# A change to a kernel

A Trainium2 kernel in Tile. Each change is traced through the code before it is run; then its result is given, and at the end why.

## The inputs

From the reference program:

~~~python
kernel_name = 'mk_perceiver_d2_seqx_r4_9baca3'
~~~

The reference program's inputs, by name, type and shape:

~~~text
x: float32 [1, 128, 256]
ctx_1024: float32 [1, 12544, 256]
mask_BxSxS2_bf1: bool [1, 128, 12544]
L0_xattn_Wq: float32 [256, 256]
L0_xattn_Wkv: float32 [256, 512]
L0_xattn_Wo: float32 [256, 256]
L0_attn_Wq: float32 [256, 768]
L0_attn_Wk: float32 [256, 768]
L0_attn_Wv: float32 [256, 1536]
L0_attn_Wg: float32 [256, 1536]
L0_attn_Wo: float32 [1536, 256]
L0_attn_conv_q: float32 [768, 4]
L0_attn_conv_k: float32 [768, 4]
L0_attn_conv_v: float32 [1536, 4]
L0_attn_Wgk: float32 [256, 12]
L0_attn_Wb: float32 [256, 12]
L0_attn_b_b: float32 [12]
L0_attn_A_log: float32 [12]
L0_attn_dt_bias: float32 [12]
L0_attn_g_norm_weight: float32 [128]
L0_ffn_router_w: float32 [8, 256]
L0_ffn_router_b: float32 [8]
L0_ffn_expert_w: float32 [8, 256, 256]
L0_ffn_expert_b: float32 [8, 256]
L1_xattn_Wq: float32 [256, 256]
L1_xattn_bq: float32 [256]
L1_xattn_Wk: float32 [256, 256]
L1_xattn_bk: float32 [256]
L1_xattn_Wv: float32 [256, 256]
L1_xattn_bv: float32 [256]
L1_attn_Wqkv: float32 [768, 256]
L1_attn_Wout: float32 [256, 256]
L1_attn_Wgate: float32 [256, 256]
L1_attn_bgate: float32 [256]
L1_attn_decay_param: float32 [16]
L1_ffn_Wg: float32 [256, 8]
L1_ffn_bg: float32 [8]
L1_ffn_We: float32 [8, 256, 256]
L1_ffn_be: float32 [8, 256]
~~~

## The kernel

This version passes the check below. Parts that the changes do not touch are left out, as marked.

~~~python
from contextlib import ExitStack
from itertools import chain
import numpy as np
import concourse.bass as bass
import concourse.tile as tile
from concourse import mybir
from concourse._compat import with_exitstack
from concourse.masks import make_identity
F32 = mybir.dt.float32
BF16 = mybir.dt.bfloat16
I32 = mybir.dt.int32
AF = mybir.ActivationFunctionType
ALU = mybir.AluOpType
AX = mybir.AxisListType
PSUM = bass.MemoryType.PSUM
PE = mybir.EngineType.PE
S = 128
D = 256
KC = D // 128
M = 12544
BLOCKS = [(r, min(512, M - r)) for r in range(0, M, 512)]
NB = len(BLOCKS)
EARLY = 18
NH = 12
DK, DV = 64, 128
NE = 8
BIG = 1e30
LIMIT = 1e15
LEVELS = (1, 2, 4, 8, 16, 32, 64)
ROW = {}
# ... lines 31 to 34 left out
):
    ROW[_name] = slice(_at, _at + _n)
    _at += _n
NROW = _at
COL_BQ, COL_BK, COL_BGATE, COL_DECAY, COL_CONV = 0, 8, 10, 12, 14
NCOL = COL_CONV + 24 * 4
def perceiver_kernel(tc: tile.TileContext, a: dict, out: bass.AP):
    nc = tc.nc
    with tc.tile_pool(name="top", bufs=1) as top:
        y = top.tile([S, D], F32, name="y_out")
        bad = top.tile([1, 1], I32, name="bad")
        network(tc, a, y, bad)
        again = nc.values_load(
            bad, min_val=0, max_val=1, skip_runtime_bounds_check_because="the result of a comparison"
        )
        with tc.If(again > 0):
            network(tc, a, y, None)
        nc.sync.dma_start(out, y)
@with_exitstack
def network(ctx: ExitStack, tc: tile.TileContext, a: dict, y_out, bad):
    nc = tc.nc
    const = ctx.enter_context(tc.tile_pool(name="const", bufs=1))
    act = ctx.enter_context(tc.tile_pool(name="act", bufs=2))
    small = ctx.enter_context(tc.tile_pool(name="small", bufs=3))
    ring = ctx.enter_context(tc.tile_pool(name="ring", bufs=4))
    ctxp = ctx.enter_context(tc.tile_pool(name="ctx", bufs=1))
    def weights(src, cols):
        t = ring.tile([128, 1536], F32, tag="w", name="w")
        n = src.shape[0] // 128
        v = t[:, : n * cols].rearrange("p (k n) -> p k n", k=n)
        nc.sync.dma_start(v, src.rearrange("(k p) n -> p k n", p=128))
        return v
    x = act.tile([S, D], F32, tag="x", name="x_in")
    nc.sync.dma_start(x, a["x"])
    row = const.tile([128, NROW], F32, name="row")
    nc.gpsimd.dma_start(row, a["row"].partition_broadcast(128))
    col = const.tile([128, NCOL], F32, name="col")
    nc.gpsimd.dma_start(col, a["col"])
    ident = const.tile([128, 128], F32, name="ident")
    make_identity(nc, ident)
    eps = const.tile([128, 2], F32, name="eps")
    nc.gpsimd.memset(eps[:, 0:1], 1e-5)
    nc.gpsimd.memset(eps[:, 1:2], 1e-6)
    places = [
        ctxp.tile([128, n // 128 * 272], F32, tag=f"ctx{b}", name=f"ctx{b}")
        for b, n in enumerate([BLOCKS[0][1]] + [n for _, n in BLOCKS])
    ]
    ctx_blocks = [
        places[b + 1][:, : KC * n].rearrange("p (k n) -> p k n", k=KC) for b, (_, n) in enumerate(BLOCKS)
    ]
# ... lines 85 to 87 left out
    ]
    def load_ctx(b):
        r, n = BLOCKS[b]
        nc.sync.dma_start(
            ctx_blocks[b], a["ctxT"][:, r : r + n].rearrange("(k p) n -> p k n", p=128)
        )
    def rsqrt(dst, src, bias, scale=1.0):
        nc.scalar.activation(dst, src, AF.Ln, bias=bias, scale=scale)
        nc.scalar.activation(dst, dst, AF.Exp, scale=-0.5)
    def layernorm(x, psum, tag):
        stats = small.tile([S, 6], F32, tag="ln_stats", name="ln_stats")
        nc.vector.bn_stats(stats, x)
        mv = small.tile([S, 2], F32, tag="ln_mv", name="ln_mv")
        nc.vector.bn_aggr(mv, stats)
        rstd = small.tile([S, 1], F32, tag="ln_rstd", name="ln_rstd")
        rsqrt(rstd, mv[:, 1:2], eps[:S, 0:1])
        h = act.tile([S, D], F32, tag="h", name="h", bufs=1)
        nc.vector.tensor_scalar(h, x, mv[:, 0:1], rstd, ALU.subtract, ALU.mult)
        hT = act.tile([128, KC, S], F32, tag="hT", name="hT", bufs=1)
        pt = psum.tile([128, 512], F32, tag=tag, name="ln_pt")
        for k in range(KC):
            nc.tensor.transpose(pt[:, k * S : (k + 1) * S], h[:, k * 128 : (k + 1) * 128], ident)
        nc.vector.tensor_copy(hT.rearrange("p k s -> p (k s)"), pt[:, : KC * S])
        return hT
    def xattn0(x, ahead):
        H, DH = 4, 64
        with (
            tc.tile_pool(name="x0_w", bufs=1) as wp,
            tc.tile_pool(name="x0_kv", bufs=2) as kvp,
            tc.tile_pool(name="x0_p", bufs=6) as pp,
            tc.tile_pool(name="x0_s", bufs=2) as sp,
            tc.tile_pool(name="x0_sc", bufs=2, space=PSUM) as ps_sc,
            tc.tile_pool(name="x0_mm", bufs=3, space=PSUM) as ps_mm,
            tc.tile_pool(name="x0_ot", bufs=1, space=PSUM) as ps_ot,
            tc.manual_schedule(engines={PE}),
        ):
            wkv = wp.tile([128, KC, 2 * D], F32, name="wkv")
            nc.sync.dma_start(wkv, a["L0_xattn_Wkv"].rearrange("(k p) n -> p k n", p=128))
            load_ctx(0)
            wq = wp.tile([128, KC, D], F32, name="wq")
            nc.sync.dma_start(wq, a["L0_xattn_Wq"].rearrange("(k p) n -> p k n", p=128))
            load_ctx(1)
            o = wp.tile([S, H, DH], F32, name="o")
            nc.gpsimd.memset(o, 0.0)
            l = wp.tile([S, H], F32, name="l")
            nc.gpsimd.memset(l, 0.0)
            m_old = sp.tile([S, H], F32, tag="m", name="m_init")
            nc.gpsimd.memset(m_old, -BIG)
            kTs, vs, pend, ots = {}, {}, {}, {}
            def keys(b, m):
                n = BLOCKS[b][1]
                if m == 0:
                    kTs[b] = kvp.tile([128, 2, 512], F32, tag="kT", name="kT")[:, :, :n]
                pk = ps_mm.tile([128, 512], F32, tag="mm", name="pk")
                for k in range(KC):
                    nc.tensor.matmul(
                        pk[:, :n], wkv[:, k, m * 128 : (m + 1) * 128], ctx_blocks[b][:, k, :],
                        start=(k == 0), stop=(k == KC - 1),
                    )
                nc.scalar.copy(kTs[b][:, m, :], pk[:, :n])
            def values(b, c0):
                if c0 == 0:
                    vs[b] = kvp.tile([128, 4, D], F32, tag="v", name="v")
                pv = ps_mm.tile([128, 2, D], F32, tag="mm", name="pv")
                for c in range(2):
                    rows = slice((c0 + c) * 128, (c0 + c + 1) * 128)
                    for k in range(KC):
                        nc.tensor.matmul(
                            pv[:, c, :], ctx_blocks[b][:, k, rows], wkv[:, k, D:],
                            start=(k == 0), stop=(k == KC - 1),
                        )
                nc.vector.tensor_copy(vs[b][:, c0 : c0 + 2, :], pv)
            def scores(b, m_old):
                r, n = BLOCKS[b]
                msk = sp.tile([S, 512], mybir.dt.uint8, tag="msk", name="msk", bufs=3)[:, :n]
                nc.sync.dma_start(msk, a["mask"][:, r : r + n])
                mb = sp.tile([S, 512], F32, tag="mb", name="mb")[:, :n]
                nc.gpsimd.tensor_scalar(mb, msk, BIG, BIG, ALU.mult, ALU.subtract)
                m_new = sp.tile([S, H], F32, tag="m", name="m_new")
                nm = sp.tile([S, H], F32, tag="nm", name="nm")
                rs = sp.tile([S, H], F32, tag="rs", name="rs")
                kT = kTs.pop(b)
                ps = []
                for m in range(2):
                    sc = ps_sc.tile([S, 2, 512], F32, tag="sc", name="sc")
                    for q in range(2):
                        rows = slice(q * DH, (q + 1) * DH)
                        nc.tensor.matmul(
                            sc[:, q, :n], qT[rows, m, :], kT[rows, m, :], start=True, stop=True
                        )
                    for q in range(2):
                        h = 2 * m + q
                        p = pp.tile([S, 512], F32, tag="p", name="p")[:, :n]
                        nc.vector.tensor_tensor_reduce(
                            out=p, in0=sc[:, q, :n], in1=mb, scale=1.0, scalar=m_old[:, h : h + 1],
                            op0=ALU.add, op1=ALU.max, accum_out=m_new[:, h : h + 1],
                        )
                        ps.append(p)
                nc.vector.tensor_scalar_mul(nm, m_new, -1.0)
                for h, p in enumerate(ps):
                    nc.scalar.activation(
                        p, p, AF.Exp, bias=nm[:, h : h + 1], accum_out=rs[:, h : h + 1]
                    )
                corr = sp.tile([S, H], F32, tag="corr", name="corr", bufs=4)
                nc.vector.tensor_add(corr, m_old, nm)
                nc.scalar.activation(corr, corr, AF.Exp)
                nc.vector.tensor_mul(l, l, corr)
                nc.vector.tensor_add(l, l, rs)
                pend[b] = (ps, [], corr)
                return m_new
            def turn(b, h):
                nch = BLOCKS[b][1] // 128
                p = pend[b][0][h]
                pt = ps_mm.tile([128, 4, S], F32, tag="mm", name="pt")
                for c in range(nch):
                    nc.tensor.transpose(pt[:, c, :], p[:, c * 128 : (c + 1) * 128], ident)
                pT = pp.tile([128, 4, S], F32, tag="pT", name="pT", bufs=4)
                if h % 2 == 0:
                    nc.vector.tensor_copy(pT[:, :nch, :], pt[:, :nch, :])
                else:
                    nc.scalar.copy(pT[:, :nch, :], pt[:, :nch, :])
                pend[b][1].append(pT)
            def weigh(b):
                nch = BLOCKS[b][1] // 128
                v, pTs = vs.pop(b), pend[b][1]
                ot = ps_ot.tile([128, 2, S], F32, tag="ot", name="ot")
                for m in range(2):
                    for c in range(nch):
                        for q in range(2):
                            h = 2 * m + q
                            nc.tensor.matmul(
                                ot[q * DH : (q + 1) * DH, m, :], v[:, c, h * DH : (h + 1) * DH],
                                pTs[h][:, c, :], start=(c == 0), stop=(c == nch - 1),
                            )
                oT = sp.tile([128, 2, S], F32, tag="oT", name="oT")
                nc.scalar.copy(oT, ot)
                ots[b] = oT
            def gather(b):
                oT, corr = ots.pop(b), pend.pop(b)[2]
                pt = ps_mm.tile([128, 512], F32, tag="mm", name="po")
                for m in range(2):
                    nc.tensor.transpose(pt[:, m * S : (m + 1) * S], oT[:, m, :], ident)
                nc.vector.tensor_mul(o, o, corr.unsqueeze(2).to_broadcast([S, H, DH]))
                nc.vector.tensor_add(o, o, pt[:, :D].rearrange("p (h d) -> p h d", h=H))
# ... lines 232 to 234 left out
            qT = wp.tile([128, 2, S], F32, name="qT")
            for m in range(2):
                pq = ps_mm.tile([128, 512], F32, tag="mm", name="pq")
                for k in range(KC):
                    nc.tensor.matmul(
                        pq[:, :S], wq[:, k, m * 128 : (m + 1) * 128], hT[:, k, :],
                        start=(k == 0), stop=(k == KC - 1),
                    )
                nc.scalar.mul(qT[:, m, :], pq[:, :S], DH**-0.5)
            wo = wp.tile([128, KC, D], F32, name="wo")
            for b in range(NB + 1):
                if b + 2 < NB:
                    load_ctx(b + 2)
                if b < NB:
                    m_old = scores(b, m_old)
                if b in ahead:
                    ahead[b]()
                if b == 1:
                    nc.sync.dma_start(wo, a["L0_xattn_Wo"].rearrange("(k p) n -> p k n", p=128))
                mine = []
                if b + 1 < NB:
                    mine += [(keys, b + 1, 0), (keys, b + 1, 1)]
                if b < NB:
                    mine += [(values, b, c0) for c0 in range(0, BLOCKS[b][1] // 128, 2)]
                for i in range(4):
                    if i < len(mine):
                        f, *args = mine[i]
                        f(*args)
                    if i == 0 and b >= 2:
                        gather(b - 2)
                    if b >= 1:
                        turn(b - 1, i)
                if b >= 1:
                    weigh(b - 1)
            gather(NB - 1)
            nc.vector.reciprocal(l, l)
            nc.vector.tensor_mul(o, o, l.unsqueeze(2).to_broadcast([S, H, DH]))
            of = o.rearrange("p h d -> p (h d)")
            oT = wp.tile([128, KC, S], F32, name="oTs")
            pt = ps_mm.tile([128, 512], F32, tag="mm", name="pot")
            for k in range(KC):
                nc.tensor.transpose(pt[:, k * S : (k + 1) * S], of[:, k * 128 : (k + 1) * 128], ident)
            nc.vector.tensor_copy(oT.rearrange("p k s -> p (k s)"), pt[:, : KC * S])
            po = ps_mm.tile([128, 512], F32, tag="mm", name="po")
            for k in range(KC):
                nc.tensor.matmul(po[:, :D], oT[:, k, :], wo[:, k, :], start=(k == 0), stop=(k == KC - 1))
            y = act.tile([S, D], F32, tag="x", name="x_xattn0")
            nc.vector.tensor_add(y, x, po[:, :D])
            return y
    def delta_net(x, wqkv, wg, wo):
        with (
            tc.tile_pool(name="gd_c", bufs=1) as cp,
            tc.tile_pool(name="gd_big", bufs=6) as bigp,
            tc.tile_pool(name="gd_g", bufs=6) as gp,
            tc.tile_pool(name="gd_ps", bufs=6, space=PSUM) as psp,
        ):
            def big(name):
                t = bigp.tile([128, NH * 128], F32, tag="big", name=name)
                return t.rearrange("p (h n) -> p h n", h=NH)
            def bank(name):
                t = psp.tile([128, 512], F32, tag="ps", name=name)
                return t.rearrange("p (h n) -> p h n", h=4)
            def group(name, n=S):
                return gp.tile([128, 4, S + 3], F32, tag="g", name=name)[:, :, :n]
            gm = cp.tile([128, 10, 128], F32, name="gm")
            nc.sync.dma_start(gm, a["gmask"])
            m_le, m_gt, ones64 = gm[:, 7, :], gm[:, 8, :], gm[:, 9, :]
            wgb = cp.tile([128, KC, 2 * NH], F32, name="wgb")
            nc.sync.dma_start(wgb, a["L0_attn_Wgb"].rearrange("(k p) n -> p k n", p=128))
            hT = layernorm(x, psp, "ps")
            pgb = psp.tile([128, 512], F32, tag="ps", name="pgb")
            for k in range(KC):
                nc.tensor.matmul(pgb[:, : 2 * NH], hT[:, k, :], wgb[:, k, :], start=(k == 0), stop=(k == KC - 1))
            z = cp.tile([S, NH], F32, name="z")
            nc.vector.tensor_add(z, pgb[:, :NH], row[:, ROW["dt_bias"]])
            beta = cp.tile([S, NH], F32, name="beta")
            nc.vector.tensor_add(beta, pgb[:, NH : 2 * NH], row[:, ROW["b_b"]])
            ea = cp.tile([S, NH], F32, name="ea")
            nc.scalar.activation(ea, row[:, ROW["A_log"]], AF.Exp)
            y = cp.tile([S, NH], F32, name="y")
            nc.vector.scalar_tensor_tensor(y, z, -1.0, z, ALU.mult, ALU.min)
            nc.scalar.activation(y, y, AF.Exp)
            w = cp.tile([S, NH], F32, name="w")
            nc.vector.tensor_scalar_add(w, y, 2.0)
            nc.vector.reciprocal(w, w)
            nc.vector.tensor_mul(w, w, y)
            w2 = cp.tile([S, NH], F32, name="w2")
            nc.vector.tensor_mul(w2, w, w)
            ser = cp.tile([S, NH], F32, name="ser")
# ... lines 324 to 329 left out
            gk = cp.tile([S, NH], F32, name="gk")
# ... lines 331 to 470 left out
            var = cp.tile([S, NH], F32, name="var")
# ... lines 472 to 484 left out
            px = psp.tile([128, 512], F32, tag="ps", name="pout")
            for h in range(NH):
                nc.tensor.matmul(px[:, :D], oT[:, h, :], wo[h // 6][:, h % 6, :], start=(h == 0), stop=(h == NH - 1))
            y = act.tile([S, D], F32, tag="x", name="x_delta")
            nc.vector.tensor_add(y, x, px[:, :D])
            return y
    def experts(x, wr, bias_row, we, be_src, top, y=None):
        with (
            tc.tile_pool(name="moe", bufs=1) as mp,
            tc.tile_pool(name="moe_ps", bufs=2, space=PSUM) as psp,
            tc.tile_pool(name="moe_y", bufs=4, space=PSUM) as psy,
        ):
            def vec(name, n=NE):
                return mp.tile([S, n], F32, tag=name, name=name)
            be = mp.tile([NE, D], F32, name="be")
            nc.sync.dma_start(be, be_src)
            hT = layernorm(x, psp, "ps")
            pl = psp.tile([128, 512], F32, tag="ps", name="pl")
# ... lines 503 to 505 left out
            for q in range(NE // 2):
                py = psy.tile([128, 2, D], F32, tag="y", name="py")
# ... lines 508 to 549 left out
            pw = psp.tile([128, 512], F32, tag="ps", name="pw")
            nc.tensor.transpose(pw[:NE, :S], w, ident)
            wT = mp.tile([NE, S], F32, name="wT")
            nc.vector.tensor_copy(wT, pw[:NE, :S])
            pb = psp.tile([128, 512], F32, tag="ps", name="pb")
            nc.tensor.matmul(pb[:, :D], wT, be, start=True, stop=True)
            if y is None:
                y = act.tile([S, D], F32, tag="x", name="x_moe")
# ... lines 558 to 563 left out
    dram = ctx.enter_context(tc.tile_pool(name="dram", bufs=1, space=bass.MemoryType.DRAM))
    kds = [dram.tile([D, n], F32, tag=f"kd{b}", name=f"kd{b}") for b, (_, n) in enumerate(BLOCKS)]
    def keys1(b, m, kp, psp, tag):
        n = BLOCKS[b][1]
        pk = psp.tile([128, 512], F32, tag=tag, name="pk")[:, :n]
# ... lines 569 to 575 left out
        kd = kp.tile([128, 512], F32, tag="kh", name="kh")[:, :n]
        nc.scalar.activation(kd, pk, AF.Identity, bias=col[:, COL_BK + m : COL_BK + m + 1])
        nc.sync.dma_start(kds[b][m * 128 : (m + 1) * 128, :], kd)
        yield
    def values1(b, psp, tag):
# ... lines 581 to 583 left out
        for c0 in range(0, n // 128, 2):
            pv = psp.tile([128, 2, D], F32, tag=tag, name="pv")
# ... lines 586 to 595 left out
    def load1(kss, b):
        n = BLOCKS[b][1]
        src = kds[b].rearrange("(m j p d) n -> j p d m n", m=2, j=4, p=2)
        for j in range(4):
            for p in range(2):
                nc.sync.dma_start(kss[b % 3][32 * j : 32 * j + 16, :, p, :n], src[j, p])
    def weigh1(x, qs, kss, cp, sp, psp, tag, loaded):
        H, DH, G = 16, 16, 4
        with (
            tc.tile_pool(name="x1_e", bufs=2) as ep,
            tc.tile_pool(name="x1_st", bufs=3, space=PSUM) as ps_st,
        ):
            xb = cp.tile([S, D], F32, name="xb")
            nc.vector.tensor_add(xb, x, row[:S, ROW["bv"]])
            zl = cp.tile([1, 128], BF16, name="zl")
            nc.gpsimd.memset(zl, 0.0)
            zr = cp.tile([1, 512], BF16, name="zr")
            nc.gpsimd.memset(zr, 0.0)
            ot = psp.tile([128, G, S], F32, tag=tag, name="ot")
            nc.tensor.matmul(ot.rearrange("p g s -> p (g s)"), zl, zr, start=True, stop=False)
            def scores(b, c):
                e = ep.tile([128, 4, G, S], F32, tag="e", name="e")
                st = [ps_st.tile([128, 2, G, S], F32, tag="st", name="st") for _ in range(2)]
                for g in range(G):
                    for j in range(4):
                        r = slice(32 * j, 32 * j + 32)
                        nc.tensor.matmul(
                            st[j // 2][:, j % 2, g, :],
                            kss[b % 3][r, g // 2, g % 2, c * 128 : (c + 1) * 128], qs[r, g, :],
                            start=True, stop=True,
                        )
                for i in range(2):
                    nc.scalar.activation(
                        e[:, 2 * i : 2 * i + 2].rearrange("p j g s -> p (j g s)"),
                        st[i].rearrange("p j g s -> p (j g s)"), AF.Exp,
                    )
                return e
            def attend(b, c, e, last):
                v = val_blocks[b]
                for g in range(G):
                    for j in range(4):
                        nc.tensor.matmul(
                            ot[32 * j : 32 * j + DH + 1, g, :],
                            v[:, c, 8 * (g // 2) + 2 * j + g % 2, :], e[:, j, g, :],
                            start=False, stop=(last and g == G - 1),
                        )
# ... lines 642 to 654 left out
            oT = cp.tile([128, G, S], F32, name="oTs")
            nc.scalar.copy(oT, ot)
            pt = psp.tile([128, 512], F32, tag=tag, name="pt")
# ... lines 658 to 660 left out
            total = sp.tile([S, G, 4], F32, tag="total", name="total")
            nc.vector.tensor_copy(total, pt4[:, :, :, DH])
            den = sp.tile([S, G, 4], F32, tag="den", name="den")
            nc.vector.reciprocal(den, total)
            y = act.tile([S, D], F32, tag="x", name="x_xattn1")
            yh = y.rearrange("s (m j p d) -> s m p j d", m=2, j=4, p=2)
            for g in range(G):
                nc.vector.tensor_mul(
                    yh[:, g // 2, g % 2], pt4[:, g, :, :DH],
                    den[:, g].unsqueeze(2).to_broadcast([S, 4, DH]),
                )
            nc.vector.tensor_add(y, y, xb)
            return y, total
    def strips1(cp):
        kss = []
        for n in range(3):
            t = cp.tile([128, 2, 2, 512], F32, name=f"ks{n}")
            nc.gpsimd.memset(t, 1.0)
            kss.append(t)
        return kss
    def queries1(hT, dst, w, cb, psp):
        for g in range(4):
            pq = psp.tile([128, 512], F32, tag="mm", name="pq")
            for k in range(KC):
                nc.tensor.matmul(
                    pq[:, :S], w[:, k, g * 128 : (g + 1) * 128], hT[:, k, :],
                    start=(k == 0), stop=(k == KC - 1),
                )
            nc.vector.tensor_scalar(
                dst[:, g, :], pq[:, :S], col[:, cb + g : cb + g + 1], 0.25, ALU.add, ALU.mult
            )
    def against(mx, qs, cp, psp):
        mpad = cp.tile([S, 2, 2, 4, 32], F32, name="mpad")
        nc.gpsimd.memset(mpad, 0.0)
        for m in range(2):
            for p in range(2):
                nc.vector.tensor_scalar_mul(
                    mpad[:, m, p, :, 16:17], mx[:, 8 * m + p : 8 * m + p + 7 : 2].unsqueeze(2), -1.0
                )
        pm = psp.tile([128, 512], F32, tag="mm", name="pm")
        for g in range(4):
            nc.tensor.transpose(
                pm[:, g * S : (g + 1) * S],
                mpad[:, g // 2, g % 2, :, :].rearrange("p j d -> p (j d)"), ident,
            )
        nc.vector.tensor_add(qs, qs, pm.rearrange("p (g s) -> p g s", g=4))
    def xattn1_first(x, wq, kp, psp, tag, rest):
        H, G = 16, 4
        with (
            tc.tile_pool(name="x1_c", bufs=1) as cp,
            tc.tile_pool(name="x1_s", bufs=2) as sp,
        ):
            qs = cp.tile([128, G, S], F32, name="qs")
            kss = strips1(cp)
            load1(kss, 0)
            load1(kss, 1)
            with (
                tc.tile_pool(name="x1_mm", bufs=2, space=PSUM) as ps_mm,
                tc.tile_pool(name="x1_sa", bufs=2, space=PSUM) as ps_sa,
            ):
                hT = layernorm(x, ps_mm, "mm")
                queries1(hT, qs, wq, COL_BQ + G, ps_mm)
                mx = sp.tile([S, H], F32, tag="mx", name="mx")
                mxh = mx.rearrange("s (m i q p) -> s i q m p", m=2, i=2, q=2)
                sa = [ps_sa.tile([S, 2, G, 128], F32, tag="sa", name="sa") for _ in range(2)]
                for g in range(G):
                    for j in range(4):
                        r = slice(32 * j, 32 * j + 32)
                        nc.tensor.matmul(
                            sa[j // 2][:, j % 2, g, :], qs[r, g, :], kss[0][r, g // 2, g % 2, :128],
                            start=True, stop=True,
                        )
                for i in range(2):
                    nc.vector.tensor_reduce(
                        mxh[:, i], sa[i].rearrange("s q (m p) n -> s q m p n", m=2), AX.X, ALU.max
                    )
                against(mx, qs, cp, ps_mm)
            rest()
            y, total = weigh1(x, qs, kss, cp, sp, psp, tag, 2)
            ok = sp.tile([S, H], F32, tag="ok", name="ok")
            nc.vector.tensor_scalar(ok, total.rearrange("s g j -> s (g j)"), LIMIT, None, ALU.is_lt)
            least = sp.tile([S, 1], F32, tag="least", name="least")
            nc.vector.tensor_reduce(least, ok, AX.X, ALU.min)
            pf = psp.tile([128, 512], F32, tag=tag, name="pf")
            nc.tensor.transpose(pf[:1, :S], least, ident)
            all_ok = sp.tile([1, 1], F32, tag="all_ok", name="all_ok")
            nc.vector.tensor_reduce(all_ok, pf[:1, :S], AX.X, ALU.min)
            nc.vector.tensor_scalar(bad, all_ok, 0.5, None, ALU.is_lt)
            return y
    def xattn1(x, wq):
        H, DH, G = 16, 16, 4
        with (
            tc.tile_pool(name="x1_c", bufs=1) as cp,
            tc.tile_pool(name="x1_s", bufs=2) as sp,
        ):
            qz = cp.tile([128, G, S], F32, name="qz")
            qs = cp.tile([128, G, S], F32, name="qs")
            mall = cp.tile([S, H, NB], F32, name="mall")
            kss = strips1(cp)
            with (
                tc.tile_pool(name="x1_k", bufs=3) as kp,
                tc.tile_pool(name="x1_sa", bufs=3, space=PSUM) as ps_sa,
                tc.tile_pool(name="x1_mm", bufs=2, space=PSUM) as ps_mm,
            ):
                hT = layernorm(x, ps_mm, "mm")
                for n, dst in enumerate((qz, qs)):
                    queries1(hT, dst, wq[n], COL_BQ + G * n, ps_mm)
                def fetch(b):
                    n = BLOCKS[b][1]
                    kd = kp.tile([128, KC, 512], F32, tag="kd", name="kd")[:, :, :n]
                    nc.sync.dma_start(kd, kds[b].rearrange("(m p) n -> p m n", p=128))
                    return kd
                def largest(b, kd, m, p):
                    n = BLOCKS[b][1]
                    sa = [ps_sa.tile([S, 2, 512], F32, tag="sa", name="sa") for _ in range(2)]
                    for j in range(4):
                        r = slice(32 * j, 32 * j + 32)
                        nc.tensor.matmul(
                            sa[j // 2][:, j % 2, :n], qz[r, 2 * m + p, :], kd[r, m, :],
                            start=True, stop=True,
                        )
                    for i in range(2):
                        h = 8 * m + 4 * i + p
                        nc.vector.tensor_reduce(
                            mall[:, h : h + 3 : 2, b], sa[i][:, :, :n], AX.X, ALU.max
                        )
                with tc.manual_schedule(engines={PE}):
# ... lines 788 to 801 left out
                mx = sp.tile([S, H], F32, tag="mx", name="mx")
                nc.vector.tensor_reduce(mx, mall, AX.X, ALU.max)
                against(mx, qs, cp, ps_mm)
            with tc.tile_pool(name="x1_ot", bufs=2, space=PSUM) as ps_ot:
                return weigh1(x, qs, kss, cp, sp, ps_ot, "ot", 0)[0]
    def decay_attention(x, wqkv, wgo):
        with (
            tc.tile_pool(name="da", bufs=1) as dp,
            tc.tile_pool(name="da_ps", bufs=1, space=PSUM) as psp,
        ):
            ones16 = dp.tile([128, 128], F32, name="ones16")
            nc.sync.dma_start(ones16, a["ones16"])
            decay = dp.tile([128, KC], F32, name="decay")
# ... lines 815 to 818 left out
            for n in range(3):
                pq = psp.tile([128, KC, S], F32, tag=f"pq{n}", name=f"pq{n}")
# ... lines 821 to 829 left out
            for n in range(2):
                t = dp.tile([128, KC, S], F32, name=f"phi{n}")
# ... lines 832 to 836 left out
            v = dp.tile([128, KC, S], F32, name="v")
            nc.scalar.copy(v, proj[2])
            kv = dp.tile([128, KC, S], F32, name="kv")
            nc.vector.tensor_mul(kv, k_, v)
            rkv = dp.tile([128, KC, S], F32, name="rkv")
            rks = dp.tile([128, KC, S], F32, name="rks")
# ... lines 843 to 848 left out
            pd = psp.tile([128, KC, S], F32, tag="pd", name="pd")
            nc.tensor.matmul(pd, ones16, rks, start=True, stop=True)
            den = dp.tile([128, KC, S], F32, name="den")
            nc.vector.tensor_scalar_max(den, pd, 1e-6)
            nc.vector.reciprocal(den, den)
            o = dp.tile([128, KC, S], F32, name="o")
            nc.vector.tensor_mul(o, rkv, den)
            gate = dp.tile([128, KC, S], F32, name="gate")
            pg = psp.tile([128, KC, S], F32, tag="pg", name="pg")
# ... lines 858 to 870 left out
            po = psp.tile([128, 512], F32, tag="po", name="po")
            for k in range(KC):
                nc.tensor.matmul(po[:, :D], o[:, k, :], wgo[:, k, D:], start=(k == 0), stop=(k == KC - 1))
            y = act.tile([S, D], F32, tag="x", name="x_decay")
            nc.vector.tensor_add(y, x, po[:, :D])
            return y
    gd = []
    ahead = {
        4 + 2 * n: lambda name=name, c=c: gd.append(weights(a[name][:, c : c + 768], 768))
        for n, (name, c) in enumerate(
            (name, c) for name in ("L0_attn_Wqk", "L0_attn_Wv") for c in (0, 768)
        )
    }
    wr = []
    for n, r in enumerate(("L0_ffn_router_w", "L1_ffn_Wg")):
        t = const.tile([128, KC, NE], F32, name=f"wr{n}")
        nc.gpsimd.dma_start(t, a[r].rearrange("(k p) n -> p k n", p=128))
        wr.append(t)
    wk1 = const.tile([128, KC, D], F32, name="wk1")
    nc.gpsimd.dma_start(wk1, a["L1_xattn_Wk"].rearrange("(k p) n -> p k n", p=128))
    wv1 = const.tile([128, KC, D], F32, name="wv1")
    nc.gpsimd.dma_start(wv1, a["L1_xattn_Wv"].rearrange("(k p) n -> p k n", p=128))
    x = xattn0(x, ahead)
    with (
        tc.tile_pool(name="k1", bufs=3) as kp,
        tc.tile_pool(name="k1_ps", bufs=2, space=PSUM) as psp,
    ):
        def make(blocks, vals):
            for b in blocks:
                for m in range(KC):
                    for _ in keys1(b, m, kp, psp, "pk"):
                        pass
                if vals:
                    for _ in values1(b, psp, "pk"):
                        pass
        wg_d = [weights(a["L0_attn_Wg"][:, n * 512 : (n + 1) * 512], 512) for n in range(3)]
        wo_d = [weights(a["L0_attn_Wo"][n * 768 : (n + 1) * 768], D) for n in range(2)]
        x = delta_net(x, gd, wg_d, wo_d)
        we0 = [weights(a["L0_ffn_expert_w"][:, n * 512 : (n + 1) * 512], 512) for n in range(NE // 2)]
        x = experts(x, wr[0], row[:, ROW["router_b"]], we0, a["L0_ffn_expert_b"], 1)
        if bad is not None:
            make(range(4), True)
            wq1 = weights(a["L1_xattn_Wq"][:, 512:], 512)
            x = xattn1_first(x, wq1, kp, psp, "pk", lambda: make(range(4, NB), True))
        else:
            make(range(EARLY), False)
    if bad is None:
        wq1 = [weights(a["L1_xattn_Wq"][:, n * 512 : (n + 1) * 512], 512) for n in range(2)]
        x = xattn1(x, wq1)
    wda = [weights(a["L1_attn_W"][:, : 3 * D], 3 * D), weights(a["L1_attn_W"][:, 3 * D :], 2 * D)]
    x = decay_attention(x, *wda)
    we1 = [weights(a["L1_ffn_We"][:, n * 512 : (n + 1) * 512], 512) for n in range(NE // 2)]
    experts(x, wr[1], row[:, ROW["bg"]], we1, a["L1_ffn_be"], 2, y_out)
def _shape_constants():
    i = np.arange(128)[:, None]
    t = np.arange(128)[None, :]
    masks = [(t // (2 * s) == i // (2 * s)) & (t // s % 2 == 1) & (i // s % 2 == 0) for s in LEVELS]
    masks += [i <= t, i > t, i // DK == t // DK]
    gmask = np.stack(masks, axis=1).astype(np.float32)
    return gmask, (i // 16 == t // 16).astype(np.float32)
def _pairs(w):
    w = w.reshape(*w.shape[:-1], 2, 4, 2, 16)
    out = np.zeros((*w.shape[:-4], 2, 2, 4, 2, 16), w.dtype)
    for p in range(2):
        out[..., :, p, :, p, :] = w[..., :, :, p, :]
    return out.reshape(*out.shape[:-5], 512)
def _strips(w):
    w = w.reshape(*w.shape[:-1], 2, 4, 2, 16)
    out = np.zeros((*w.shape[:-4], 2, 2, 4, 2, 16), w.dtype)
    for p in range(2):
        out[..., :, p, :, 0, :] = w[..., :, :, p, :]
    return out.reshape(*out.shape[:-5], 512)
def _laid_out(i):
    i = {k: np.asarray(v) for k, v in i.items()}
    f32 = np.float32
    gmask, ones16 = _shape_constants()
    row = np.zeros(NROW, f32)
    for name, v in (
        ("b_b", i["L0_attn_b_b"]), ("A_log", i["L0_attn_A_log"]), ("dt_bias", i["L0_attn_dt_bias"]),
        ("g_norm", i["L0_attn_g_norm_weight"]), ("router_b", i["L0_ffn_router_b"]),
        ("bg", i["L1_ffn_bg"]), ("bv", i["L1_xattn_bv"]), ("iota", np.arange(NE, dtype=f32)),
    ):
        row[ROW[name]] = v
    conv = np.concatenate([i["L0_attn_conv_q"], i["L0_attn_conv_k"], i["L0_attn_conv_v"]])
    col = np.concatenate(
        [
            _pairs(i["L1_xattn_bq"]).reshape(4, 128).T,
            _strips(i["L1_xattn_bq"]).reshape(4, 128).T,
            i["L1_xattn_bk"].reshape(2, 128).T,
            i["L1_attn_bgate"].reshape(2, 128).T,
            np.repeat(i["L1_attn_decay_param"], 16).reshape(2, 128).T,
            conv.reshape(24, 128, 4).transpose(1, 0, 2).reshape(128, 96),
        ],
        axis=1,
    )
    return {
        "x": i["x"][0],
        "ctxT": i["ctx_1024"][0].T,
        "mask": i["mask_BxSxS2_bf1"][0].view(np.uint8),
        "row": row,
        "col": col,
        "gmask": gmask,
        "ones16": ones16,
        "L0_xattn_Wq": i["L0_xattn_Wq"],
        "L0_xattn_Wkv": i["L0_xattn_Wkv"],
        "L0_xattn_Wo": i["L0_xattn_Wo"],
        "L0_attn_Wqk": np.concatenate([i["L0_attn_Wq"], i["L0_attn_Wk"]], axis=1),
        "L0_attn_Wv": i["L0_attn_Wv"],
        "L0_attn_Wg": i["L0_attn_Wg"],
        "L0_attn_Wo": i["L0_attn_Wo"],
        "L0_attn_Wgb": np.concatenate([i["L0_attn_Wgk"], i["L0_attn_Wb"]], axis=1),
        "L0_ffn_router_w": i["L0_ffn_router_w"].T,
        "L0_ffn_expert_w": i["L0_ffn_expert_w"].transpose(2, 0, 1).reshape(D, NE * D),
        "L0_ffn_expert_b": i["L0_ffn_expert_b"],
        "L1_xattn_Wq": np.concatenate([_pairs(i["L1_xattn_Wq"].T), _strips(i["L1_xattn_Wq"].T)], axis=1),
        "L1_xattn_Wk": i["L1_xattn_Wk"].T,
        "L1_xattn_Wv": i["L1_xattn_Wv"].T,
        "L1_attn_W": np.concatenate(
            [i["L1_attn_Wqkv"].T, i["L1_attn_Wgate"].T, i["L1_attn_Wout"].T], axis=1
        ),
        "L1_ffn_Wg": i["L1_ffn_Wg"],
        "L1_ffn_We": i["L1_ffn_We"].transpose(2, 0, 1).reshape(D, NE * D),
        "L1_ffn_be": i["L1_ffn_be"],
    }
def kernel(**inputs):
    import concourse.bacc as _bacc
    from concourse.bass_utils import run_bass_kernel_spmd as _run
    nc = _bacc.Bacc("TRN2", target_bir_lowering=False, num_devices=1)
    arrays, args = {}, {}
    for name, v in _laid_out(inputs).items():
        v = np.ascontiguousarray(v)
        arrays[f"in_{name}"] = v
        args[name] = nc.dram_tensor(
            f"in_{name}", v.shape, mybir.dt.from_np(v.dtype), kind="ExternalInput"
        ).ap()
    out = nc.dram_tensor("out_0", (S, D), F32, kind="ExternalOutput").ap()
    with tile.TileContext(nc) as tc:
        perceiver_kernel(tc, args, out)
    r = _run(nc, [arrays], core_ids=[0])
    return r.results[0]["out_0"].reshape(1, S, D)
~~~

## The check

Each version is built for the chip and then run in the instruction-level simulator with its race detector on. The run must end, and the outputs must be finite and agree with the reference within bounds. A version can fail by a data race, a semaphore race, a deadlock, NaN or inf, wrong values, a read of memory that it has not written, or a refusal by the build. The simulator fills memory that was never written with NaN and refuses most reads of bytes that still belong to an earlier tile. Tile gives a tile its slot at its first write; tiles of one tag take their slots in the order in which the code first writes them, while other ready work may be reordered; a deadlock over slots is found when the kernel is built. The race detector takes semaphore waits and drains, with what follows from them, as order. Queue order serves between TensorE's matmuls and transposes, except in the row-tile case below; on another engine it does not order a compute instruction's write after an earlier compute instruction's read, whatever the distance. It also counts as data races, when nothing orders them, two engines on one PSUM bank and 32-partition quadrant, reads included; two matmuls from different row tiles of one tiling mode into one bank and quadrant; and two Pool instructions in which different Q7 cores both read or both write the same 16 partitions, the cores being counted from each operand's start partition. A wait on an engine's compute instruction covers its earlier compute instructions. Most reads of SBUF or PSUM bytes last written under another tensor's name are refused, padding included.

## Change 1, to the kernel above

~~~diff
--- before.py
+++ after.py
@@ -9,6 +9,7 @@
 F32 = mybir.dt.float32
 BF16 = mybir.dt.bfloat16
 I32 = mybir.dt.int32
+U8 = mybir.dt.uint8
 AF = mybir.ActivationFunctionType
 ALU = mybir.AluOpType
 AX = mybir.AxisListType
@@ -159,7 +160,7 @@
                 nc.vector.tensor_copy(vs[b][:, c0 : c0 + 2, :], pv)
             def scores(b, m_old):
                 r, n = BLOCKS[b]
-                msk = sp.tile([S, 512], mybir.dt.uint8, tag="msk", name="msk", bufs=3)[:, :n]
+                msk = sp.tile([S, 512], U8, tag="msk", name="msk", bufs=3)[:, :n]
                 nc.sync.dma_start(msk, a["mask"][:, r : r + n])
                 mb = sp.tile([S, 512], F32, tag="mb", name="mb")[:, :n]
                 nc.gpsimd.tensor_scalar(mb, msk, BIG, BIG, ALU.mult, ALU.subtract)
@@ -275,6 +276,171 @@
             for k in range(KC):
                 nc.tensor.transpose(pt[:, k * S : (k + 1) * S], of[:, k * 128 : (k + 1) * 128], ident)
             nc.vector.tensor_copy(oT.rearrange("p k s -> p (k s)"), pt[:, : KC * S])
+            po = ps_mm.tile([128, 512], F32, tag="mm", name="po")
+            for k in range(KC):
+                nc.tensor.matmul(po[:, :D], oT[:, k, :], wo[:, k, :], start=(k == 0), stop=(k == KC - 1))
+            y = act.tile([S, D], F32, tag="x", name="x_xattn0")
+            nc.vector.tensor_add(y, x, po[:, :D])
+            return y
+    def xattn0_first(x, ahead, ok):
+        H, DH = 4, 64
+        with (
+            tc.tile_pool(name="x0_w", bufs=1) as wp,
+            tc.tile_pool(name="x0_kv", bufs=2) as kvp,
+            tc.tile_pool(name="x0_e", bufs=3) as ep,
+            tc.tile_pool(name="x0_s", bufs=2) as sp,
+            tc.tile_pool(name="x0_st", bufs=2, space=PSUM) as ps_st,
+            tc.tile_pool(name="x0_mm", bufs=3, space=PSUM) as ps_mm,
+            tc.tile_pool(name="x0_ot", bufs=1, space=PSUM) as ps_ot,
+            tc.manual_schedule(engines={PE}),
+        ):
+            wkv = wp.tile([128, KC, 2 * D], F32, name="wkv")
+            nc.sync.dma_start(wkv, a["L0_xattn_Wkv"].rearrange("(k p) n -> p k n", p=128))
+            load_ctx(0)
+            wq = weights(a["L0_xattn_Wq"], D)
+            m0 = sp.tile([S, 512], U8, tag="m0", name="m0", bufs=1)
+            nc.sync.dma_start(m0, a["mask"][:, :512])
+            load_ctx(1)
+            ones = wp.tile([128, 128], F32, name="ones")
+            nc.gpsimd.memset(ones, 1.0)
+            wo = wp.tile([128, KC, D], F32, name="wo")
+            nc.gpsimd.dma_start(wo, a["L0_xattn_Wo"].rearrange("(k p) n -> p k n", p=128))
+            zl = wp.tile([1, 128], BF16, name="zl")
+            nc.gpsimd.memset(zl, 0.0)
+            zr = wp.tile([1, 256], BF16, name="zr")
+            nc.gpsimd.memset(zr, 0.0)
+            sums = wp.tile([128, 4, 2, S], F32, name="sums")
+            nc.gpsimd.memset(sums, 0.0)
+            nm = wp.tile([128, 4, S], F32, name="nm")
+            kTs, vs, es = {}, {}, {}
+            def keys(b):
+                n = BLOCKS[b][1]
+                kTs[b] = kvp.tile([128, 2, 512], F32, tag="kT", name="kT")[:, :, :n]
+                for m in range(2):
+                    pk = ps_mm.tile([128, 512], F32, tag="mm", name="pk")
+                    for k in range(KC):
+                        nc.tensor.matmul(
+                            pk[:, :n], wkv[:, k, m * 128 : (m + 1) * 128], ctx_blocks[b][:, k, :],
+                            start=(k == 0), stop=(k == KC - 1),
+                        )
+                    nc.scalar.copy(kTs[b][:, m, :], pk[:, :n])
+            def values(b):
+                vs[b] = kvp.tile([128, 4, D], F32, tag="v", name="v")
+                for c0 in range(0, BLOCKS[b][1] // 128, 2):
+                    pv = ps_mm.tile([128, 2, D], F32, tag="mm", name="pv")
+                    for c in range(2):
+                        rows = slice((c0 + c) * 128, (c0 + c + 1) * 128)
+                        for k in range(KC):
+                            nc.tensor.matmul(
+                                pv[:, c, :], ctx_blocks[b][:, k, rows], wkv[:, k, D:],
+                                start=(k == 0), stop=(k == KC - 1),
+                            )
+                    nc.scalar.copy(vs[b][:, c0 : c0 + 2, :], pv)
+            def scores(b):
+                r, n = BLOCKS[b]
+                msk = sp.tile([128, 512], U8, tag="msk", name="msk", bufs=3)[:, :n]
+                nc.sync.dma_start(msk, a["maskT"][:, r : r + n])
+                es[b] = []
+                for c0 in range(0, n // 128, 2):
+                    mb = sp.tile([128, 2, S], F32, tag="mb", name="mb")
+                    nc.gpsimd.tensor_scalar(
+                        mb, msk[:, c0 * 128 : (c0 + 2) * 128].rearrange("p (c s) -> p c s", c=2),
+                        BIG, BIG, ALU.mult, ALU.subtract,
+                    )
+                    shift = sp.tile([128, 4, 2, S], F32, tag="shift", name="shift")
+                    nc.gpsimd.tensor_add(
+                        shift, mb.unsqueeze(1).to_broadcast([128, 4, 2, S]),
+                        nm.unsqueeze(2).to_broadcast([128, 4, 2, S]),
+                    )
+                    st = ps_st.tile([128, 4, 2, S], F32, tag="st", name="st")
+                    for m in range(2):
+                        for c in range(2):
+                            for q in range(2):
+                                rows = slice(q * DH, (q + 1) * DH)
+                                nc.tensor.matmul(
+                                    st[:, 2 * q + m, c, :],
+                                    kTs[b][rows, m, (c0 + c) * 128 : (c0 + c + 1) * 128], qT[rows, m, :],
+                                    start=True, stop=True,
+                                )
+                    e = ep.tile([128, 4, 2, S], F32, tag="e", name="e")
+                    nc.vector.tensor_add(e, st, shift)
+                    nc.scalar.activation(e, e, AF.Exp)
+                    nc.vector.tensor_add(sums, sums, e)
+                    es[b].append(e)
+            def weigh(b, last):
+                v = vs.pop(b)
+                for i, e in enumerate(es.pop(b)):
+                    for m in range(2):
+                        for c in range(2):
+                            for q in range(2):
+                                h = 2 * m + q
+                                nc.tensor.matmul(
+                                    ot[q * DH : (q + 1) * DH, m, :],
+                                    v[:, 2 * i + c, h * DH : (h + 1) * DH], e[:, 2 * q + m, c, :],
+                                    start=False, stop=last and i == BLOCKS[b][1] // 256 - 1 and m == c == 1,
+                                )
+            keys(0)
+            hT = layernorm(x, ps_mm, "mm")
+            qT = wp.tile([128, 2, S], F32, name="qT")
+            for m in range(2):
+                pq = ps_mm.tile([128, 512], F32, tag="mm", name="pq")
+                for k in range(KC):
+                    nc.tensor.matmul(
+                        pq[:, :S], wq[:, k, m * 128 : (m + 1) * 128], hT[:, k, :],
+                        start=(k == 0), stop=(k == KC - 1),
+                    )
+                nc.scalar.mul(qT[:, m, :], pq[:, :S], DH**-0.5)
+            mb0 = sp.tile([S, 512], F32, tag="mb0", name="mb0", bufs=1)
+            nc.gpsimd.tensor_scalar(mb0, m0, BIG, BIG, ALU.mult, ALU.subtract)
+            mx = sp.tile([S, 4], F32, tag="mx", name="mx")
+            for m in range(2):
+                sc = ps_st.tile([S, 2, 512], F32, tag="st", name="sc")
+                for q in range(2):
+                    rows = slice(q * DH, (q + 1) * DH)
+                    nc.tensor.matmul(sc[:, q, :], qT[rows, m, :], kTs[0][rows, m, :], start=True, stop=True)
+                for q in range(2):
+                    t = ep.tile([128, 1024], F32, tag="e", name="t")[:, :512]
+                    nc.vector.tensor_tensor_reduce(
+                        out=t, in0=sc[:, q, :], in1=mb0, scale=1.0, scalar=-BIG,
+                        op0=ALU.add, op1=ALU.max, accum_out=mx[:, 2 * q + m : 2 * q + m + 1],
+                    )
+            values(0)
+            keys(1)
+            diag = ep.tile([128, 8, S], F32, tag="e", name="diag")[:, :4, :]
+            for i in range(4):
+                nc.vector.tensor_scalar(diag[:, i, :], ident, mx[:, i : i + 1], -1.0, ALU.mult, ALU.mult)
+            pn = ps_mm.tile([128, 4, S], F32, tag="mm", name="pn")
+            nc.tensor.matmul(pn, ones, diag, start=True, stop=True)
+            nc.vector.tensor_copy(nm, pn)
+            ot = ps_ot.tile([128, 2, S], F32, tag="ot", name="ot")
+            nc.tensor.matmul(ot.rearrange("p m s -> p (m s)"), zl, zr, start=True, stop=False)
+            for b in range(NB):
+                if b + 2 < NB:
+                    load_ctx(b + 2)
+                if b in ahead:
+                    ahead[b]()
+                if b > 1:
+                    keys(b)
+                if b > 0:
+                    values(b)
+                    weigh(b - 1, False)
+                scores(b)
+            weigh(NB - 1, True)
+            pl = ps_mm.tile([128, 2, S], F32, tag="mm", name="pl")
+            for m in range(2):
+                for c in range(2):
+                    for q in range(2):
+                        nc.tensor.matmul(
+                            pl[q * DH : (q + 1) * DH, m, :], ones[:, :DH], sums[:, 2 * q + m, c, :],
+                            start=(c == 0), stop=(c == 1),
+                        )
+            low = wp.tile([128, 2, S], F32, name="low")
+            nc.vector.tensor_scalar(low, pl, LIMIT, None, ALU.is_lt)
+            nc.vector.tensor_reduce(ok, low.rearrange("p m s -> p (m s)"), AX.X, ALU.min)
+            rl = wp.tile([128, 2, S], F32, name="rl")
+            nc.vector.reciprocal(rl, pl)
+            oT = wp.tile([128, 2, S], F32, name="oT")
+            nc.vector.tensor_mul(oT, ot, rl)
             po = ps_mm.tile([128, 512], F32, tag="mm", name="po")
             for k in range(KC):
                 nc.tensor.matmul(po[:, :D], oT[:, k, :], wo[:, k, :], start=(k == 0), stop=(k == KC - 1))
@@ -704,7 +870,7 @@
                 mpad[:, g // 2, g % 2, :, :].rearrange("p j d -> p (j d)"), ident,
             )
         nc.vector.tensor_add(qs, qs, pm.rearrange("p (g s) -> p g s", g=4))
-    def xattn1_first(x, wq, kp, psp, tag, rest):
+    def xattn1_first(x, wq, kp, psp, tag, rest, ok0):
         H, G = 16, 4
         with (
             tc.tile_pool(name="x1_c", bufs=1) as cp,
@@ -741,6 +907,7 @@
             nc.vector.tensor_scalar(ok, total.rearrange("s g j -> s (g j)"), LIMIT, None, ALU.is_lt)
             least = sp.tile([S, 1], F32, tag="least", name="least")
             nc.vector.tensor_reduce(least, ok, AX.X, ALU.min)
+            nc.vector.tensor_tensor(least, least, ok0, ALU.min)
             pf = psp.tile([128, 512], F32, tag=tag, name="pf")
             nc.tensor.transpose(pf[:1, :S], least, ident)
             all_ok = sp.tile([1, 1], F32, tag="all_ok", name="all_ok")
@@ -890,7 +1057,11 @@
     nc.gpsimd.dma_start(wk1, a["L1_xattn_Wk"].rearrange("(k p) n -> p k n", p=128))
     wv1 = const.tile([128, KC, D], F32, name="wv1")
     nc.gpsimd.dma_start(wv1, a["L1_xattn_Wv"].rearrange("(k p) n -> p k n", p=128))
-    x = xattn0(x, ahead)
+    if bad is not None:
+        ok0 = const.tile([128, 1], F32, name="ok0")
+        x = xattn0_first(x, ahead, ok0)
+    else:
+        x = xattn0(x, ahead)
     with (
         tc.tile_pool(name="k1", bufs=3) as kp,
         tc.tile_pool(name="k1_ps", bufs=2, space=PSUM) as psp,
@@ -911,7 +1082,7 @@
         if bad is not None:
             make(range(4), True)
             wq1 = weights(a["L1_xattn_Wq"][:, 512:], 512)
-            x = xattn1_first(x, wq1, kp, psp, "pk", lambda: make(range(4, NB), True))
+            x = xattn1_first(x, wq1, kp, psp, "pk", lambda: make(range(4, NB), True), ok0)
         else:
             make(range(EARLY), False)
     if bad is None:
@@ -967,6 +1138,7 @@
         "x": i["x"][0],
         "ctxT": i["ctx_1024"][0].T,
         "mask": i["mask_BxSxS2_bf1"][0].view(np.uint8),
+        "maskT": i["mask_BxSxS2_bf1"][0].view(np.uint8).reshape(S, -1, 128).transpose(2, 1, 0).reshape(128, -1),
         "row": row,
         "col": col,
         "gmask": gmask,
~~~

### Trace

1. Hunks.
- `U8` becomes a name for uint8; the `msk` line in `xattn0` uses it and is otherwise unchanged.
- New `xattn0_first`: pools `x0_w`, `x0_kv` (2), `x0_e` (3), `x0_s` (2), PSUM `x0_st` (2), `x0_mm` (3), `x0_ot` (1). Scores are held transposed, with keys on partitions, and `wq` comes from `ring` tag "w".
- `xattn1_first` takes `ok0` and mins it into `least`.
- The caller allocates `ok0` in `const` and picks the first or the old version by `bad`.
- New input `maskT`.

2. Is PSUM oversubscribed? `st` is [128,4,2,128] fp32 = 4096 B = 2 banks, two slots = 4. `sc` [S,2,512] shares the tag at the same size. "mm" takes 3 banks and `ot` 1. 4+3+1 = 8, the whole of PSUM and no more.

3. Is SBUF oversubscribed? Per partition, new pools:
- `x0_w`: 4096+512+2048+256+512+4096+2048+1024+3·1024 = 17664.
- `x0_kv`: 2·4096+2·4096 = 16384. `x0_e`: 3·4096 = 12288.
- `x0_s`: 512+1536+2048+8192+2048+64 = 14400. Sum 60736.
- Outside: ctx 25·4352+2176 = 110976; ring 24576; act 4096; small 288; top 1056; const about 7040 with `ok0`, taking 444 row floats from `_laid_out`. Sum 148032.

Total 208768 against about 212,800, so about 4,000 B spare. As a second bound, `delta_net` in the passing code holds big 36864, g 6·2112 = 12672, k1 6144, gm 5120 and small tiles, over 61400 B on the same base. So the new phase is not the peak. `ok0` adds 32 B to that peak, whose full total is partly left out.

4. Layout of the mask. `reshape(S, -1, 128).transpose(2, 1, 0).reshape(128, -1)` puts key offset p on rows and chunk·128+s on columns. Block b reads r = 512b, that is chunks 4b to 4b+3; `msk[:, c0*128 : (c0+2)*128]` viewed (c s) gives [key, chunk, query]. The scores use lhsT `kTs[b][rows, m, chunk]`, so output partitions are keys and columns are queries. Last block: r = 12288, n = 256, one c0. The indices agree.

5. Row tiles in one bank? `st[:, 2*q+m, c, :]`: index 0 and 1 (q=0) occupy floats 0..511, bank 0; indices 2 and 3 (q=1) occupy bank 1. Rows q·64 give row tile q, so each row tile has its own bank. `sc[:, q, :]` maps q to the same banks, so slot reuse keeps the mapping. Each start=True clears bits of its bank only; data of the earlier columns remain, as the Trainium skill's PSUM page says of first_mm, and none of these groups accumulates. No conflict.

6. The `ot` accumulation. `zl` [1,128] by `zr` [1,256], start=True, zeroes and marks all 256 columns over 128 partitions; all later writes use start=False. No second start falls in that bank, so groups m=0 and m=1 and both q halves keep their sums over 25 blocks. Matmuls have K=128 and differ only in column tiles. The K=1 opener is in PE order before them, and it is not another row tile of their mode. Last: b=24, i = 0 = 256//256-1, stop set.

7. The `pl` groups: order m, c, q. For m=0, c=0, q=0 starts quadrants 0-1 and q=1 quadrants 2-3; c=1 adds. Only then does m=1 start and clear bits, when m=0 is complete. Row q·64+d holds the total for head 2m+q, matching `ot[q*DH.., m]` and `e[:, 2*q+m]`. `tensor_mul(oT, ot, rl)` therefore normalises the right head, and oT's chunk m, partition q·64+d is feature 64(2m+q)+d, which is `wo`'s row order.

8. The shift. `mx[:, 2*q+m]` takes the maximum for head 2m+q over block 0 with `mb0`. `diag[:, i, :]` is ident times mx times -1, and ones.T @ diag gives -mx[s,i] on every partition: `pn` is one bank, 512 columns. `nm.unsqueeze(2)` broadcasts over c. An unmasked block-0 key gives a sum of at least about 1, so `rl` is finite. A query with all of block 0 masked would give nm = 1e30 and an infinite exp on later keys; that depends on inputs not printed. This remains a possibility only.

9. Slots and deadlock, with PE in program order.
- `kT`: keys(0), keys(1) before the loop; keys(2) at b=2 needs kT0, whose readers `sc` and scores(0) come earlier.
- `v`: values(2) needs v0, read by weigh(0) at b=1.
- "e": four `t`, then `diag`, then e tiles. Each `t` has no reader; `diag` frees after `pn`. At b=1 weigh(0) precedes scores(1), so two e's are held at most when new ones are wanted; middle trips repeat that.
- "mm" is emptied by Scalar or Vector copies that wait on nothing later in PE.
- ring: `wq`, then gd at b=4, 6, 8, 10; the fourth gd takes `wq`'s slot, last read by `pq`. The later `wg_d` requests free as the gd weights are consumed, as before.

No cycle is left.

10. Operands. GpSimd computes on or fills `msk`, `mb`, `nm`, `shift`, `m0`, `mb0`, `ones`, `zl`, `zr` and `sums`, all in SBUF, all starting at partition 0. `nm` broadcast has three free dims, within the three-3-D-pattern layout in the Trainium skill's DVE scalar page, where partitions are counted separately. Vector `e = st + shift`, `oT = ot * rl` have one PSUM input each. Vector inputs all start in quadrant 0. The float `scalar=-BIG` in `tensor_tensor_reduce` replaces a pointer; the Trainium skill says immediates are fp32, so the hardware form exists, though the builder's check of it is unseen.

11. Reads before writes. `sums` by memset, `nm` by copy from `pn`, all four columns of `mx`, diag's four slices, `qT` both m, `low` whole. For n=256 only the first 256 columns of `kT` and two chunks of `v` are read. `ok0` [128,1] is written by the reduce of `low` before `tensor_tensor(least, least, ok0, ALU.min)`, and only on the `bad is not None` path, where it is also read. `qT` and `ot` are bound before the closures run. Each is covered.

12. Ordering between engines. `sums` is updated by Vector only after the GpSimd memset, with Tile waits; `e` is changed in place by Scalar, then read by Vector and PE, all through tracked tiles. `sums` is read by `pl` after the last add. Nothing here bypasses Tile.

13. Weighing. The riskiest access is the pair of row-tile matmuls into one `st` tile, closed by `st[:, 2 * q + m, c, :]` giving each row tile its own bank. Lesser doubts are the immediate initial value, tight SBUF and the input mask. The forecast is a pass.

Verdict before the run: it passes the check (chance of passing: 82 in 100).

### Result

The version passed the check. It also gave the right result on a Trainium2 chip.

## Why change 1 passed

A near version deadlocked:

~~~text
DeadlockException: Deadlock detected!
Tile w_2091 (needed by I-2092, InstDMACopy from kernel.py::66) is waiting for a slot of tag 'w' (without tag= or offset=, a tile's tag is its name) of pool 'ring' (bufs=4); all of that tag's slots are held by w_526, w_678, w_830, w_982.
Tile pv_3092 (needed by I-3093, InstMatmult from kernel.py::754) is waiting for a slot of tag 'pk' of pool 'k1_ps' (bufs=2); all of that tag's slots are held by pk_3079, pk_3085.
If the tiles on a line above must be live at the same time, raise bufs= for their tag or give some of them another tag.
  line 1178, in kernel: with tile.TileContext(nc) as tc:
~~~

From that version to this one:

~~~diff
--- before.py
+++ after.py
@@ -304,4 +304,6 @@
             ones = wp.tile([128, 128], F32, name="ones")
             nc.gpsimd.memset(ones, 1.0)
+            wo = wp.tile([128, KC, D], F32, name="wo")
+            nc.gpsimd.dma_start(wo, a["L0_xattn_Wo"].rearrange("(k p) n -> p k n", p=128))
             zl = wp.tile([1, 128], BF16, name="zl")
             nc.gpsimd.memset(zl, 0.0)
@@ -398,5 +400,5 @@
                     nc.tensor.matmul(sc[:, q, :], qT[rows, m, :], kTs[0][rows, m, :], start=True, stop=True)
                 for q in range(2):
-                    t = sp.tile([S, 512], F32, tag="t", name="t", bufs=1)
+                    t = ep.tile([128, 1024], F32, tag="e", name="t")[:, :512]
                     nc.vector.tensor_tensor_reduce(
                         out=t, in0=sc[:, q, :], in1=mb0, scale=1.0, scalar=-BIG,
@@ -405,5 +407,5 @@
             values(0)
             keys(1)
-            diag = sp.tile([S, 4, S], F32, tag="diag", name="diag", bufs=1)
+            diag = ep.tile([128, 8, S], F32, tag="e", name="diag")[:, :4, :]
             for i in range(4):
                 nc.vector.tensor_scalar(diag[:, i, :], ident, mx[:, i : i + 1], -1.0, ALU.mult, ALU.mult)
@@ -425,5 +427,4 @@
                 scores(b)
             weigh(NB - 1, True)
-            wo = weights(a["L0_xattn_Wo"], D)
             pl = ps_mm.tile([128, 2, S], F32, tag="mm", name="pl")
             for m in range(2):
~~~

The change could most easily have broken on the `ring` slots. `weights()` takes tag "w", `bufs=4`. In `xattn0_first` the first request is `wq`; the four `gd` requests follow at b = 4, 6, 8, 10. The first three fill the other slots and the fourth takes `wq`'s, last read by the `pq` matmuls. All four slots then hold `gd` weights, which are handed to `delta_net(x, gd, wg_d, wo_d)`, and that call needs the `x` returned here.

The near version asked for one more slot before that: `wo = weights(a["L0_xattn_Wo"], D)` after the block loop. The message says `w_2091` waits while `w_526, w_678, w_830, w_982` hold all slots. The message does not name them, but the holders' numbers lie an even 152 apart, as requests made at every second block would; so they are the four `gd` tiles, and `w_2091` is the next ring request in the code, `wo`. `wo` feeds the `po` matmul, `po` feeds `x`, and only `delta_net` releases the `gd` tiles: a cycle. The `pv_3092` wait on "pk" is likely secondary; the message does not show why `pk_3079` and `pk_3085` are held.

Here `wo = wp.tile([128, KC, D], F32, name="wo")` has its own place in `x0_w`, so the next ring request after the fourth `gd` is `wg_d`, and the `x` returned here waits for none. The other differing lines move `t` and `diag` to tag "e" and touch no ring slot. The rule is in the message and the code: a tile waits until a slot of its tag is free.

The trace in hindsight. Step 9 decided it: its ring list, `wq` then four `gd`, is complete up to `wg_d`, though it never says that `wo` must stay out of the ring, and it closes with "as before". Step 3 placed `wo` in `x0_w`; its sums recount to 60736, 148032 and 208768.

Step 10 has one false attribution, "where partitions are counted separately": the page names `s3s3d3_tt` as three 3-D patterns and says nothing there on partitions. That page also describes the Vector engine, while the addition into `shift` runs on GpSimd.

The result settles the doubts about the builder taking `scalar=-BIG` and about the space. The row total of 444 floats in step 3 was inferred from `_laid_out`, since the `ROW` lines are partly left out.

To carry over. When a change adds a weight load through a shared slot ring, list the ring's requests in code order and check that no request falls between the prefetch that fills the ring and the consumer that releases it, if that consumer depends on the new load.
